# Per-part store semaphores for the three-way bf16 split of keys and queries in the projection phase

A Trainium2 kernel in raw Bass, reviewed for correctness before it was run.

## The reference

~~~python
import numpy as np
import jax
import jax.numpy as jnp
def _softmax(x, axis=-1):
    return jax.nn.softmax(x, axis=axis)
def _gelu(x):
    return jax.nn.gelu(x, approximate=True)
def _silu(x):
    return jax.nn.silu(x)
def _sigmoid(x):
    return jax.nn.sigmoid(x)
def _layernorm(x, axis=-1, eps=1e-05):
    m = jnp.mean(x, axis=axis, keepdims=True)
    v = jnp.var(x, axis=axis, keepdims=True)
    return (x - m) / jnp.sqrt(v + eps)
def _scatter_add(tgt, idx, src, axis=0):
    return tgt.at[idx].add(src)
def _segment_sum(src, seg, n):
    return jax.ops.segment_sum(src, seg, n)
kernel_name = 'mk_adaln_d1_jaxref_r4_19d30b'
def setup_inputs(seed: int=0):
    np.random.seed(seed)
    _w = jnp.asarray
    def _L0_attn_setup():
        import jax, jax.numpy as jnp
        import numpy as np
        import math
        N_HEAD = 16
        HEAD_QKV = 256
        WM_DECAY_LENGTH = 512
        WM_DECAY_RATE = 1.0
        WM_ECHOIC = 16
        def decay_weight_matrix(n):
            dl = WM_DECAY_LENGTH - WM_ECHOIC + 1
            nums = jnp.linspace(0.0, 1.0, dl)
            decay_values = 1.0 - jnp.power(nums, 1.0 / (np.e * WM_DECAY_RATE))
            decay_values = jnp.concatenate([jnp.ones(WM_ECHOIC - 1), decay_values])
            decay_values = decay_values[:n]
            idx = jnp.arange(n)[:, None] - jnp.arange(n)[None, :]
            mat = decay_values[jnp.clip(idx, 0, n - 1)]
            return jnp.tril(mat).astype(jnp.float32)
        key = jax.random.key(seed)
        k1, k2, k3 = jax.random.split(key, 3)
        B, T, C = (2, 512, 256)
        x = jax.random.normal(k1, (B, T, C), dtype=jnp.float32)
        W_attn = jax.random.normal(k2, (C, 3 * HEAD_QKV), dtype=jnp.float32) * (1.0 / math.sqrt(C))
        W_proj = jax.random.normal(k3, (HEAD_QKV, C), dtype=jnp.float32) * (1.0 / math.sqrt(HEAD_QKV))
        return {'x': x, 'W_attn': W_attn, 'W_proj': W_proj}
    _L0_attn_in = _L0_attn_setup()
    def _L0_ffn_setup():
        import jax, jax.numpy as jnp
        import numpy as np
        ALPHA = 1.0
        key = jax.random.key(seed)
        ks = jax.random.split(key, 7)
        B, S, IN, OUT = (8, 2048, 256, 256)
        RANK, DDIM, UDIM = (4, 100, 50)
        return {'hidden_states': jax.random.normal(ks[0], (B, S, IN), dtype=jnp.float32), 'W': jax.random.normal(ks[1], (OUT, IN), dtype=jnp.float32) * 0.02, 'b': jax.random.normal(ks[2], (OUT,), dtype=jnp.float32) * 0.02, 'lora_down': jax.random.normal(ks[3], (RANK, DDIM), dtype=jnp.float32) * 0.1, 'lora_up': jax.random.normal(ks[4], (UDIM, RANK), dtype=jnp.float32) * 0.1, 'down_aux': jax.random.normal(ks[5], (DDIM, IN), dtype=jnp.float32) * 0.03, 'up_aux': jax.random.normal(ks[6], (OUT, UDIM), dtype=jnp.float32) * 0.03}
    _L0_ffn_in = _L0_ffn_setup()
    _L0_c = _w((lambda *s: np.random.randn(*s).astype(np.float32) * 0.05)(1, 256))
    _L0_wmod = _w((lambda *s: np.random.randn(*s).astype(np.float32) * 0.05)(256, 6 * 256) * 256 ** (-0.5))
    _d = {'L0_attn_x': _L0_attn_in['x'], 'L0_attn_W_attn': _L0_attn_in['W_attn'], 'L0_attn_W_proj': _L0_attn_in['W_proj'], 'L0_ffn_W': _L0_ffn_in['W'], 'L0_ffn_b': _L0_ffn_in['b'], 'L0_ffn_lora_down': _L0_ffn_in['lora_down'], 'L0_ffn_lora_up': _L0_ffn_in['lora_up'], 'L0_ffn_down_aux': _L0_ffn_in['down_aux'], 'L0_ffn_up_aux': _L0_ffn_in['up_aux'], 'L0_c': _L0_c, 'L0_wmod': _L0_wmod}
    _x0 = _d['L0_attn_x']
    _d['L0_attn_x'] = jax.random.normal(jax.random.fold_in(jax.random.key(seed), 1), (1, 4096, 256), dtype=_x0.dtype)
    del _x0
    return _d
def reference(L0_attn_x, L0_attn_W_attn, L0_attn_W_proj, L0_ffn_W, L0_ffn_b, L0_ffn_lora_down, L0_ffn_lora_up, L0_ffn_down_aux, L0_ffn_up_aux, L0_c, L0_wmod):
    def _L0_attn_ref(x, W_attn, W_proj):
        import jax, jax.numpy as jnp
        import numpy as np
        import math
        N_HEAD = 16
        HEAD_QKV = 256
        WM_DECAY_LENGTH = 512
        WM_DECAY_RATE = 1.0
        WM_ECHOIC = 16
        def decay_weight_matrix(n):
            dl = WM_DECAY_LENGTH - WM_ECHOIC + 1
            nums = jnp.linspace(0.0, 1.0, dl)
            decay_values = 1.0 - jnp.power(nums, 1.0 / (np.e * WM_DECAY_RATE))
            decay_values = jnp.concatenate([jnp.ones(WM_ECHOIC - 1), decay_values])
            decay_values = decay_values[:n]
            idx = jnp.arange(n)[:, None] - jnp.arange(n)[None, :]
            mat = decay_values[jnp.clip(idx, 0, n - 1)]
            return jnp.tril(mat).astype(jnp.float32)
        B, T, C = x.shape
        hd = HEAD_QKV // N_HEAD
        qkv = x @ W_attn
        q, k, v = jnp.split(qkv, 3, axis=-1)
        q = q.reshape(B, T, N_HEAD, hd).transpose(0, 2, 1, 3)
        k = k.reshape(B, T, N_HEAD, hd).transpose(0, 2, 1, 3)
        v = v.reshape(B, T, N_HEAD, hd).transpose(0, 2, 1, 3)
        att = jnp.einsum('bhqd,bhkd->bhqk', q, k) * (1.0 / math.sqrt(hd))
        causal = jnp.tril(jnp.ones((T, T), dtype=bool))
        att = jnp.where(causal, att, -jnp.inf)
        att = jax.nn.softmax(att, axis=-1)
        att = att * decay_weight_matrix(T)
        y = jnp.einsum('bhqk,bhkd->bhqd', att, v)
        y = y.transpose(0, 2, 1, 3).reshape(B, T, HEAD_QKV)
        return y @ W_proj
    def _L0_ffn_ref(hidden_states, W, b, lora_down, lora_up, down_aux, up_aux):
        import jax, jax.numpy as jnp
        import numpy as np
        ALPHA = 1.0
        lilora_weight = up_aux @ (lora_up @ (lora_down @ down_aux))
        base = jnp.einsum('bsi,oi->bso', hidden_states, W) + b
        delta = jnp.einsum('bsi,oi->bso', hidden_states, lilora_weight)
        return base + ALPHA * delta
    x = L0_attn_x
    mod = (_silu(L0_c) @ L0_wmod).reshape(L0_c.shape[0], 6, 1, -1)
    sa, ca, ga, sb, cb, gb = (mod[:, 0], mod[:, 1], mod[:, 2], mod[:, 3], mod[:, 4], mod[:, 5])
    ga = (2 * (ga >= 0) - 1) * jnp.maximum(jnp.abs(ga), 0.25)
    gb = (2 * (gb >= 0) - 1) * jnp.maximum(jnp.abs(gb), 0.25)
    h = _layernorm(x, axis=-1) * (1 + ca) + sa
    x = x + ga * _L0_attn_ref(h, L0_attn_W_attn, L0_attn_W_proj)
    h = _layernorm(x, axis=-1) * (1 + cb) + sb
    x = x + gb * _L0_ffn_ref(h, L0_ffn_W, L0_ffn_b, L0_ffn_lora_down, L0_ffn_lora_up, L0_ffn_down_aux, L0_ffn_up_aux)
    return x
_drawn_inputs = setup_inputs
def setup_inputs(seed=0):
    import zlib
    import numpy as np
    out = dict(_drawn_inputs(seed))
    spreads = {}
    factors = {'L0_attn_W_attn': 4.512,
     'L0_attn_W_proj': 4.462,
     'L0_ffn_b': 200.0,
     'L0_ffn_lora_down': 8.0,
     'L0_ffn_lora_up': 8.0,
     'L0_ffn_down_aux': 8.0,
     'L0_ffn_up_aux': 8.0,
     'L0_ffn_W': 8.0}
    for name, (base, spread) in spreads.items():
        noise = np.random.default_rng([zlib.crc32(name.encode()), seed]).standard_normal(out[name].shape)
        drawn = base * np.exp(spread * noise) if base else spread * noise
        out[name] = jnp.asarray(drawn.astype(out[name].dtype))
    for name, factor in factors.items():
        out[name] = (out[name] * factor).astype(out[name].dtype)
    return out
~~~

## The kernel before

This version passed the check below.

Parts that the change does not touch are left out, as marked.

~~~python
import concourse.bass as bass
from concourse import mybir
from contextlib import ExitStack
def kernel_body(nc, x, w_attn, w_proj, ffn_wT, ffn_b, lora_downT, lora_upT, down_aux, up_auxT,
                            cond_cols, w_mod, ident_in, causal_in, decay_cols, out):
    fp32 = mybir.dt.float32
    bf16 = mybir.dt.bfloat16
    ALU = mybir.AluOpType
    ACT = mybir.ActivationFunctionType
    AX_X = mybir.AxisListType.X
    P = 128
    T, C = x.shape
    CH = C // P
    NT = T // P
    NH, HD = 16, 16
    PARTS = 3
    PAIRS = [(0, 0), (0, 1), (0, 2), (1, 0), (1, 1), (2, 0)]
    SROWS = len(PAIRS) * HD
    G = 4
    GT = G * P
    NG = NT // G
    EPS = 1e-5
    BANK = 512
    CW = 2 * BANK
    RING = 3
    WIN = 5
    VR = 8
    SCORE_SCALE = -0.25
    SUM_LIMIT = 1e37
    def chunks(i):
        return -(-(i + 1) * P // CW)
    def chunk_keys(i, c):
        n = (i + 1) * P
        return max(0, n - CW * (c + 1)), n - CW * c
    def blocks(i):
        return min(WIN, i + 1)
    def jobs(i):
        nb = blocks(i)
        return [(0, min(3, nb))] + ([(3, nb)] if nb > 3 else [])
    NCMAX = chunks(NT - 1)
    first_multi = min(i for i in range(NT) if chunks(i) > 1)
    chunk_base = [0]
    for i in range(NT):
        chunk_base.append(chunk_base[-1] + NH * chunks(i))
    older_base = [0]
    for i in range(NT):
        older_base.append(older_base[-1] + NH * (chunks(i) - 1))
    jobs_base = [0]
    for i in range(NT):
        jobs_base.append(jobs_base[-1] + len(jobs(i)) * NH)
    class Unit:
        def __init__(self, i, q, s):
            self.i, self.q, self.s = i, q, s
            self.h = q * 3 + s
            self.nc = chunks(i)
            self.buf = (i * NH + s) % RING
            self.jobs = jobs(i)
        def chunk(self, c):
            return self.h * self.nc + (chunk_base[self.i] + c)
        def units(self):
            return self.h + self.i * NH
        def older(self, c):
            return self.h * (self.nc - 1) + (older_base[self.i] + c - 1)
        def place(self, c):
            if self.nc <= 2:
                return (self.i * NH + self.s - c) % RING
            return 0 if c == 0 else 1 + (c - 1) % 2
        def place_free(self, c):
            prev = self.back(1)
            if self.nc == 1:
                n = self.chunk(0) - (RING - 1)
                return None if isinstance(n, int) and n <= 0 else n
            if self.nc == 2:
                return prev.chunk(0) + c
            if c == 0:
                return prev.chunk(0) + 1
            if c <= 2:
                last = max(range(1, prev.nc), key=lambda k: (prev.nc > 2 and k % 2 == c % 2, k))
                return prev.chunk(last) + 1
            return self.chunk(c - 2) + 1
        def slot(self):
            return (self.s - 1) % 3
        def groups_before_reuse(self):
            if isinstance(self.h, int) and self.h < 2:
                return self.i * GROUPS
            return self.q + (self.i * GROUPS + 1 + (self.s - 1) // 3)
        def groups_issued(self):
            if isinstance(self.h, int) and self.h < 2:
                return self.i * GROUPS + self.h
            return self.q + (self.i * GROUPS + (self.s + 2) // 3)
        def all_jobs(self):
            return self.h * len(self.jobs) + jobs_base[self.i]
        def back(self, lag):
            if isinstance(self.q, int):
                h = self.h - lag
                i = self.i
                if h < 0:
                    h, i = h + NH, i - 1
                return Unit(i, h // 3, h % 3) if i >= 0 else None
            s = self.s - lag
            return Unit(self.i, self.q + s // 3, s % 3)
    PEEL = 4
    def tile_units(eng, i, body):
        for h in range(PEEL):
            body(Unit(i, h // 3, h % 3), h)
        with eng.Fori(0, (NH - PEEL) // 3) as k:
            for r in range(3):
                s = PEEL + r
                body(Unit(i, k + s // 3, s % 3), None)
    TLAG = 2
    GROUPS = 1 + (NH - 1) // 3
    def paired(eng, n, body):
        for g in (0, 1):
            body(g, g, 0, g, n - 1 - g)
        with eng.Fori(1, n // 2 - 1) as k:
            for b in range(2):
                body(k * 2 + b, b, k, 2, 2)
        for g in (n - 2, n - 1):
            body(g, g % 2, g // 2, 2, n - 1 - g)
    parts_d = nc.dram_tensor("parts_d", [PARTS, 2, C, T], bf16, kind="Internal").ap()
    v_d = nc.dram_tensor("v_d", [T, C], fp32, kind="Internal").ap()
    y_d = nc.dram_tensor("y_d", [T, C], fp32, kind="Internal").ap()
    x_tiles = x.rearrange("(t p) c -> p t c", p=P)
    v_tiles = v_d.rearrange("(t p) c -> p t c", p=P)
    y_tiles = y_d.rearrange("(t p) c -> p t c", p=P)
    out_tiles = out.rearrange("(t p) c -> p t c", p=P)
    ctx = ExitStack()
    with ctx:
        def sb(name, shape, dt, scope=ctx):
            return scope.enter_context(nc.sbuf_tensor(name, shape, dt))
        def sem(name):
            return ctx.enter_context(nc.semaphore(name))
        k_stack = sb("k_stack", [SROWS, NH, T], bf16)
        ident = sb("ident", [P, P], fp32)
        ident_b = sb("ident_b", [P, P], bf16)
        causal = sb("causal", [P, P], bf16)
        wp_g = sb("wp_g", [P, CH, C], fp32)
        wf_g = sb("wf_g", [P, CH, C], fp32)
        f_bias = sb("f_bias", [P, C], fp32)
        eps_t = sb("eps_t", [P, 1], fp32)
        cond_loaded = sem("cond_loaded")
        wm_loaded = sem("wm_loaded")
        wa_loaded = sem("wa_loaded")
        aux_loaded = sem("aux_loaded")
        x_loaded = [sem(f"x_loaded{b}") for b in range(2)]
        v_step = sem("v_step")
        a_step = sem("a_step")
        pe_step = sem("pe_step")
        stat6_done = sem("stat6_done")
        stats_ready = sem("stats_ready")
        std_ready = sem("std_ready")
        rstd_done = sem("rstd_done")
        xn_ready = sem("xn_ready")
        xnT_ready = sem("xnT_ready")
        hT_by_act = sem("hT_by_act")
        hT_by_dve = sem("hT_by_dve")
        kq_ready = sem("kq_ready")
        v_ready = sem("v_ready")
        kq_out = sem("kq_out")
        v_out = sem("v_out")
        high_ready = sem("high_ready")
        rest1_ready = sem("rest1_ready")
        mid_ready = sem("mid_ready")
        low_ready = sem("low_ready")
        parts_stored = [sem(f"parts_stored{b}") for b in range(2)]
        v_stored = [sem(f"v_stored{b}") for b in range(2)]
        k_loaded = sem("k_loaded")
        s1 = ExitStack()
        with s1:
            w0 = sb("w0", [P, 9 * CH * C], fp32, s1)
            wmod_t = w0[:, 0:6 * CH * C].rearrange("p (h n) -> p h n", h=CH)
            wa = w0[:, 6 * CH * C:].rearrange("p (h n) -> p h n", h=CH)
            wa_f = w0[:, 0:3 * CH * C].rearrange("p (h n) -> p h n", h=CH)
            hT_odd = w0[:, 3 * CH * C:3 * CH * C + CH * GT].rearrange("p (h t) -> p h t", h=CH)
            v_sb = w0[:, 6 * CH * C:6 * CH * C + G * C].rearrange("p (t c) -> p t c", t=G)
            ld_t = sb("ld_t", [100, 4], fp32, s1)
            lu_t = sb("lu_t", [4, 50], fp32, s1)
            da_t = sb("da_t", [100, C], fp32, s1)
            ua_t = sb("ua_t", [50, C], fp32, s1)
            b_row = sb("b_row", [1, C], fp32, s1)
            ones_t = sb("ones_t", [P, P], fp32, s1)
            cnd = sb("cnd", [P, CH], fp32, s1)
            sil = sb("sil", [P, CH], fp32, s1)
            tmp_c = sb("tmp_c", [P, CH], fp32, s1)
            kq32 = sb("kq32", [P, 2, 4, GT], fp32, s1)
            sil_bc = kq32[:, 0, 0, 0:CH * P].rearrange("p (h n) -> p h n", h=CH)
            sh_a = kq32[:, 0, 1, 0:CH * P].rearrange("p (h n) -> p h n", h=CH)
            mod_c = sb("mod_c", [P, 4, CH], fp32, s1)
            gates = sb("gates", [P, 2, C], fp32, s1)
            kq_bias = sb("kq_bias", [P, 4], fp32, s1)
            v_bias = sb("v_bias", [P, C], fp32, s1)
            a2_t = sb("a2_t", [4, C], fp32, s1)
            a3_t = sb("a3_t", [50, C], fp32, s1)
            xs = sb("xs", [P, 2, G, C], fp32, s1)
            sh_b = xs[:, 0, 0, :].rearrange("p (h n) -> p h n", h=CH)
            gsign = xs[:, 0, 2:4, :]
            xn = sb("xn", [P, G, C], fp32, s1)
            st6 = sb("st6", [P, 2, G, 6], fp32, s1)
            mv = sb("mv", [P, 2, G, 2], fp32, s1)
            sd = sb("sd", [P, 2, G], fp32, s1)
            rsd = sb("rsd", [P, 2, G], fp32, s1)
            hT = [sb("hT", [P, CH, GT], fp32, s1)[:], hT_odd]
            part = [sb(f"part{n}", [P, 4, GT], bf16, s1) for n in range(PARTS)]
            pt_ps = s1.enter_context(nc.psum_tensor("pt_ps", [P, CH, GT], fp32))
            kq_ps = s1.enter_context(nc.psum_tensor("kq_ps", [P, 4, GT], fp32))
            v_ps = s1.enter_context(nc.psum_tensor("v_ps", [P, G, C], fp32))
            w_ps = kq_ps
            KQ_OFF = [C, C + P, 0, P]
            SHIFT_A, SCALE_A, SHIFT_B, SCALE_B = range(4)
            MOD_OF = [0, 1, 3, 4]
            wa_d = w_attn.rearrange("(h p) n -> p h n", p=P)
            PE_MOD, PE_GATES, PE_BIAS, PE_A2, PE_A3, PE_LW, PE_FB = range(1, 8)
            V_EPS, V_SIL, V_SH, V_BIAS, V_A2, V_A3, V_WF = 2, 7, 10, 20, 21, 22, 30
            block = s1.enter_context(nc.Block())
            @block.sync
            def _(sp):
                sp.dma_start(cnd[:], cond_cols).then_inc(cond_loaded, 16)
                sp.dma_start(wmod_t, w_mod.rearrange("(h p) n -> p h n", p=P)).then_inc(wm_loaded, 16)
                def load_x(g, b):
                    sp.dma_start(xs[:, b], x_tiles[:, bass.ds(g * G, G), :]).then_inc(x_loaded[b], 16)
                load_x(0, 0)
                for dst, src in ((ident[:], ident_in), (wa, wa_d)):
                    sp.dma_start(dst, src).then_inc(wa_loaded, 16)
                load_x(1, 1)
                for dst, src in ((wp_g[:], w_proj.rearrange("(h p) n -> p h n", p=P)),
                                 (wf_g[:], ffn_wT.rearrange("(h p) n -> p h n", p=P)),
                                 (ld_t[:], lora_downT), (lu_t[:], lora_upT), (da_t[:], down_aux),
                                 (ua_t[:], up_auxT), (b_row[:], ffn_b), (causal[:], causal_in)):
                    sp.dma_start(dst, src).then_inc(aux_loaded, 16)
                sp.wait_ge(xn_ready, 1)
                load_x(2, 0)
                def body(g, b, k, first, last):
                    tok = bass.ds(g * GT, GT)
                    if g + 3 < NG:
                        sp.wait_ge(xn_ready, g + 2)
                        load_x(g + 3, 1 - b)
                    for n, ready in ((0, high_ready), (None, v_out), (1, mid_ready), (2, low_ready)):
                        sp.wait_ge(ready, g + 1)
                        if n is None:
                            sp.dma_start(v_tiles[:, bass.ds(g * G, G), :], v_sb).then_inc(v_stored[b], 16)
                            continue
                        for kq in range(2):
                            sp.dma_start(parts_d[n, kq].rearrange("(m p) t -> p m t", p=P)[:, :, tok],
                                         part[n][:, 2 * kq:2 * kq + 2, :]).then_inc(parts_stored[b], 16)
                    sp.wait_ge(parts_stored[b], (k + 1) * 96)
                    for j, (_, kp) in enumerate(PAIRS):
                        sp.dma_start(k_stack[HD * j:HD * (j + 1), :, tok],
                                     parts_d[kp, 0, :, tok].rearrange("(h d) t -> d h t", d=HD)).then_inc(k_loaded, 16)
                for g in range(NG):
                    body(g, g % 2, g // 2, min(g, 2), min(NG - 1 - g, 2))
                sp.wait_ge(k_loaded, 16 * len(PAIRS) * NG)
                for b in range(2):
                    sp.wait_ge(v_stored[b], 16 * (NG // 2))
            @block.scalar
            def _(act):
                act.wait_ge(cond_loaded, 16)
                nc.scalar.activation(tmp_c[:], cnd[:], ACT.Exp, scale=-1.0).then_inc(a_step, 1)
                act.wait_ge(v_step, V_EPS)
                def std(g, b):
                    act.wait_ge(stats_ready, g + 1)
                    nc.scalar.activation(sd[:, b, :], mv[:, b, :, 1], ACT.Sqrt, bias=eps_t[:, 0:1]).then_inc(std_ready, 1)
                def half_hT(g, b):
                    act.wait_ge(xnT_ready, g + 1)
                    nc.scalar.copy(hT[b][:, 0, :], pt_ps[:, 0, :]).then_inc(hT_by_act, 1)
                std(0, 0)
                half_hT(0, 0)
                std(1, 1)
                def body(g, b, k, first, last):
                    if first >= 2:
                        act.wait_ge(low_ready, g - 1)
                    elif first == 0:
                        act.wait_ge(v_step, V_BIAS)
                    for m in range(4):
                        act.wait_ge(kq_ready, g * 4 + (m + 1))
                        nc.scalar.activation(kq32[:, b, m, :], kq_ps[:, m, :], ACT.Identity, bias=kq_bias[:, m:m + 1]
                                             ).then_inc(kq_out, 1)
                    if last >= 1:
                        if first >= 1:
                            act.wait_ge(v_ready, g)
                        half_hT(g + 1, 1 - b)
                    if first >= 1:
                        act.wait_ge(parts_stored[1 - b], (k + b) * 96)
                    act.wait_ge(kq_out, g * 4 + 4)
                    nc.scalar.copy(part[0][:], kq32[:, b]).then_inc(high_ready, 1)
                    if last >= 2:
                        std(g + 2, b)
                    act.wait_ge(rest1_ready, g + 1)
                    nc.scalar.copy(part[1][:], kq32[:, b]).then_inc(mid_ready, 1)
                paired(act, NG, body)
            @block.gpsimd
            def _(pool):
                def body(g, b, k, first, last):
                    pool.wait_ge(mid_ready, g + 1)
                    nc.gpsimd.tensor_tensor(part[2][:], kq32[:, b], part[1][:], ALU.subtract).then_inc(low_ready, 1)
                paired(pool, NG, body)
            steps = [0]
            @block.vector
            def _(dve):
                def step(ins):
                    steps[0] += 1
                    ins.then_inc(v_step, 1)
                    return steps[0]
                def serial(ins):
                    dve.wait_ge(v_step, step(ins))
                step(nc.vector.memset(ones_t[:], 1.0))
                serial(nc.vector.memset(eps_t[:], EPS))
                assert steps[0] == V_EPS
                dve.wait_ge(a_step, 1)
                serial(nc.vector.tensor_scalar_add(tmp_c[:], tmp_c[:], 1.0))
                serial(nc.vector.reciprocal(tmp_c[:], tmp_c[:]))
                serial(nc.vector.tensor_tensor(sil[:], cnd[:], tmp_c[:], ALU.mult))
                for cc in range(CH):
                    n = step(nc.vector.tensor_scalar(sil_bc[:, cc, :], ones_t[:], sil[:, cc:cc + 1], None, ALU.mult))
                assert n == V_SIL
                def stats(g, b, k):
                    dve.wait_ge(x_loaded[b], (k + 1) * 16)
                    for t in range(G):
                        last = nc.vector.bn_stats(st6[:, b, t, :], xs[:, b, t, :])
                    last.then_inc(stat6_done, 1)
                def means(g, b):
                    for t in range(G):
                        last = nc.vector.bn_aggr(mv[:, b, t, :], st6[:, b, t, :])
                    last.then_inc(stats_ready, 1)
                def normalise(g, b):
                    dve.wait_ge(std_ready, g + 1)
                    nc.vector.reciprocal(rsd[:, b, :], sd[:, b, :]).then_inc(rstd_done, 1)
                    dve.wait_ge(rstd_done, g + 1)
                    for t in range(G):
                        last = nc.vector.tensor_scalar(xn[:, t, :], xs[:, b, t, :], mv[:, b, t, 0:1],
                                                       rsd[:, b, t:t + 1], ALU.subtract, ALU.mult)
                    last.then_inc(xn_ready, 1)
                def half_hT(g, b):
                    dve.wait_ge(xnT_ready, g + 1)
                    nc.vector.tensor_copy(hT[b][:, 1, :], pt_ps[:, 1, :]).then_inc(hT_by_dve, 1)
                stats(0, 0, 0)
                dve.wait_ge(stat6_done, 1)
                means(0, 0)
                dve.wait_ge(stats_ready, 1)
                normalise(0, 0)
                dve.wait_ge(pe_step, PE_MOD)
                serial(nc.vector.tensor_copy(mod_c[:], w_ps[:, 2, 0:8].rearrange("p (v h) -> p v h", h=CH)))
                for cc in range(CH):
                    n = step(nc.vector.tensor_scalar(sh_a[:, cc, :], ones_t[:], mod_c[:, SHIFT_A, cc:cc + 1], None, ALU.mult))
                assert n == V_SH
                for v in (SCALE_A, SCALE_B):
                    serial(nc.vector.tensor_scalar_add(mod_c[:, v, :], mod_c[:, v, :], 1.0))
                dve.wait_ge(pe_step, PE_GATES)
                step(nc.vector.tensor_copy(gates[:].rearrange("p a c -> p (a c)"), w_ps[:, 0, :]))
                dve.wait_ge(wa_loaded, 32)
                for cc in range(CH):
                    step(nc.vector.tensor_scalar(wa_f[:, cc, 0:C], wa[:, cc, 0:C], mod_c[:, SCALE_A, cc:cc + 1],
                                                 SCORE_SCALE, ALU.mult, ALU.mult))
                    step(nc.vector.tensor_scalar(wa_f[:, cc, C:3 * C], wa[:, cc, C:3 * C],
                                                 mod_c[:, SCALE_A, cc:cc + 1], None, ALU.mult))
                half_hT(0, 0)
                stats(1, 1, 0)
                dve.wait_ge(stat6_done, 2)
                means(1, 1)
                dve.wait_ge(pe_step, PE_BIAS)
                step(nc.vector.tensor_copy(kq_bias[:, 0:2], w_ps[:, 2, 0:2]))
                step(nc.vector.tensor_scalar(kq_bias[:, 2:4], w_ps[:, 2, 2:4], SCORE_SCALE, None, ALU.mult))
                serial(nc.vector.tensor_copy(v_bias[:], w_ps[:, 1, 0:C]))
                assert steps[0] == V_BIAS
                def body(g, b, k, first, last):
                    if last >= 1:
                        dve.wait_ge(xnT_ready, g + 1)
                        dve.wait_ge(stats_ready, g + 2)
                        normalise(g + 1, 1 - b)
                    if last >= 2:
                        stats(g + 2, b, k + 1)
                    if last >= 1:
                        if first >= 1:
                            dve.wait_ge(v_ready, g)
                        if last >= 2:
                            dve.wait_ge(stat6_done, g + 3)
                        half_hT(g + 1, 1 - b)
                    if last >= 2:
                        means(g + 2, b)
                    dve.wait_ge(high_ready, g + 1)
                    nc.vector.tensor_tensor(kq32[:, b], kq32[:, b], part[0][:], ALU.subtract).then_inc(rest1_ready, 1)
                    dve.wait_ge(v_ready, g + 1)
                    if first >= 1:
                        dve.wait_ge(v_stored[1 - b], (k + b) * 16)
                    nc.vector.tensor_tensor(v_sb, v_ps[:], v_bias[:].unsqueeze(1).to_broadcast([P, G, C]),
                                            ALU.add).then_inc(v_out, 1)
                paired(dve, NG, body)
                dve.wait_ge(pe_step, PE_A2)
                assert step(nc.vector.tensor_copy(a2_t[:], w_ps[0:4, 3, 0:C])) == V_A2
                dve.wait_ge(pe_step, PE_A3)
                assert step(nc.vector.tensor_copy(a3_t[:], w_ps[0:50, 3, 0:C])) == V_A3
                g2 = gates[:].rearrange("p a c -> p (a c)")
                s2 = gsign.rearrange("p a c -> p (a c)")
                serial(nc.vector.tensor_scalar(s2, g2, 0.0, 2.0, ALU.is_ge, ALU.mult))
                serial(nc.vector.tensor_scalar_add(s2, s2, -1.0))
                serial(nc.vector.tensor_tensor(g2, g2, s2, ALU.mult))
                serial(nc.vector.scalar_tensor_tensor(g2, g2, 0.25, s2, ALU.max, ALU.mult))
                for cc in range(CH):
                    step(nc.vector.tensor_scalar(sh_b[:, cc, :], ones_t[:], mod_c[:, SHIFT_B, cc:cc + 1], None, ALU.mult))
                dve.wait_ge(pe_step, PE_LW)
                for cc in range(CH):
                    serial(nc.vector.tensor_tensor(wf_g[:, cc, :], wf_g[:, cc, :], w_ps[:, 3, C * cc:C * (cc + 1)], ALU.add))
                assert steps[0] == V_WF
                dve.wait_ge(pe_step, PE_FB)
                for cc in range(CH):
                    step(nc.vector.tensor_tensor(wp_g[:, cc, :], wp_g[:, cc, :], gates[:, 0, :], ALU.mult))
                    step(nc.vector.scalar_tensor_tensor(wf_g[:, cc, :], wf_g[:, cc, :], mod_c[:, SCALE_B, cc:cc + 1],
                                                        gates[:, 1, :], ALU.mult, ALU.mult))
                step(nc.vector.tensor_tensor(f_bias[:], w_ps[:, 0, 0:C], gates[:, 1, :], ALU.mult))
                serial(nc.vector.tensor_copy(ident_b[:], ident[:]))
            @block.tensor
            def _(pe):
                def transposes(g):
                    pe.wait_ge(xn_ready, g + 1)
                    for t in range(G):
                        for cc in range(CH):
                            last = nc.tensor.transpose(pt_ps[:, cc, P * t:P * (t + 1)], xn[:, t, P * cc:P * (cc + 1)], ident[:])
                    last.then_inc(xnT_ready, 1)
                pe.wait_ge(wm_loaded, 16)
                pe.wait_ge(v_step, V_SIL)
                for a, v in enumerate(MOD_OF):
                    for hf in range(CH):
                        for cc in range(CH):
                            last = nc.tensor.matmul(w_ps[:, 2, 2 * a + hf:2 * a + hf + 1],
                                                    wmod_t[:, cc, C * v + P * hf:C * v + P * (hf + 1)],
                                                    sil[:, cc:cc + 1], start=(cc == 0), stop=(cc == CH - 1))
                last.then_inc(pe_step, 1)
                for a, v in ((0, 2), (1, 5)):
                    for cc in range(CH):
                        last = nc.tensor.matmul(w_ps[:, 0, C * a:C * (a + 1)], sil_bc[:, cc, :],
                                                wmod_t[:, cc, C * v:C * (v + 1)], start=(cc == 0), stop=(cc == CH - 1))
                last.then_inc(pe_step, 1)
                pe.wait_ge(wa_loaded, 32)
                transposes(0)
                pe.wait_ge(v_step, V_SH)
                for m in range(4):
                    for cc in range(CH):
                        nc.tensor.matmul(w_ps[:, 2, m:m + 1], wa[:, cc, KQ_OFF[m]:KQ_OFF[m] + P],
                                         mod_c[:, SHIFT_A, cc:cc + 1], start=(cc == 0), stop=(cc == CH - 1))
                for cc in range(CH):
                    last = nc.tensor.matmul(w_ps[:, 1, 0:C], sh_a[:, cc, :], wa[:, cc, 2 * C:3 * C],
                                            start=(cc == 0), stop=(cc == CH - 1))
                last.then_inc(pe_step, 1)
                pe.wait_ge(v_step, V_BIAS)
                def body(g, b, k, first, last):
                    pe.wait_ge(hT_by_act, g + 1)
                    pe.wait_ge(hT_by_dve, g + 1)
                    for m in range(4):
                        if first >= 1:
                            pe.wait_ge(kq_out, g * 4 + (m - 3))
                        for cc in range(CH):
                            mm = nc.tensor.matmul(kq_ps[:, m, :], wa_f[:, cc, KQ_OFF[m]:KQ_OFF[m] + P], hT[b][:, cc, :],
                                                  start=(cc == 0), stop=(cc == CH - 1))
                        mm.then_inc(kq_ready, 1)
                    if last >= 1:
                        transposes(g + 1)
                    if first >= 1:
                        pe.wait_ge(v_out, g)
                    for t in range(G):
                        for cc in range(CH):
                            mm = nc.tensor.matmul(v_ps[:, t, :], hT[b][:, cc, P * t:P * (t + 1)], wa_f[:, cc, 2 * C:3 * C],
                                                  start=(cc == 0), stop=(cc == CH - 1))
                    mm.then_inc(v_ready, 1)
                paired(pe, NG, body)
                pe.wait_ge(kq_out, 4 * NG)
                pe.wait_ge(aux_loaded, 128)
                nc.tensor.matmul(w_ps[0:4, 3, 0:C], ld_t[:], da_t[:], start=True, stop=True).then_inc(pe_step, 1)
                pe.wait_ge(v_step, V_A2)
                nc.tensor.matmul(w_ps[0:50, 3, 0:C], lu_t[:], a2_t[:], start=True, stop=True).then_inc(pe_step, 1)
                pe.wait_ge(v_step, V_A3)
# ... lines 470 to 478 left out
        def attention(full):
# ... lines 480 to 502 left out
            with s2:
# ... lines 504 to 510 left out
                TC = 32
# ... lines 512 to 523 left out
                s_ps = s2.enter_context(nc.psum_tensor(tag + "s_ps", [P, RING, CW], fp32))
                t_ps = s2.enter_context(nc.psum_tensor(tag + "t_ps", [P, 2, BANK], fp32))
# ... lines 526 to 613 left out
                def _(pe):
                    def body(u, peeled):
# ... lines 616 to 628 left out
                        SPLIT = 2
# ... lines 630 to 660 left out
                @block.scalar
                def _(act):
                    def exponential(u, c):
                        k0, k1 = chunk_keys(u.i, c)
                        b = u.place(c)
                        if full:
                            act.wait_ge(max_ready, u.chunk(c) + 1)
                        elif c == 0:
                            act.wait_ge(max_ready, u.units() + 1)
                        else:
                            act.wait_ge(older_ready, u.older(c) + 1)
                        par = u.i % 2
                        cm = c if full else 0
                        dst = src = s_ps[:, b, 0:k1 - k0]
                        if c == 0:
                            old = u.back(RING)
                            if old is not None:
                                act.wait_ge(job_ready, old.all_jobs() + len(old.jobs))
                            dst = probs[:, u.buf, 0:k1 - k0]
                        nc.scalar.activation(dst, src, ACT.Exp, bias=negmax[:, par, u.h, cm:cm + 1], scale=-1.0,
                                             accum_out=sums[:, par, u.h, c:c + 1]).then_inc(exp_done, 1)
                    def weights(i):
                        act.wait_ge(spread_ready, i + 1 - first_multi)
                        n = chunks(i)
                        nc.scalar.activation(weight[:, :, 0:n], spread[:, :, 0:n], ACT.Exp).then_inc(weight_ready, 1)
# ... lines 686 to 690 left out
                    for i in range(NT):
                        tile_units(act, i, body)
                    if full:
                        weights(NT - 1)
                @block.gpsimd
                def _(pool):
                    nc.gpsimd.memset(vstage0[:], 0.0).then_inc(zeroed, 1)
                    nc.gpsimd.memset(vstage[:], 0.0).then_inc(zeroed, 1)
                    pool.wait_ge(zeroed, 2)
                    def stage(i, q, heads):
                        nb = blocks(i)
# ... lines 702 to 711 left out
                    def last_group(i):
                        pool.wait_ge(group_done, GROUPS * i + GROUPS - 1)
                        stage(i, GROUPS - 2, 3)
                    def body(u, peeled):
                        if peeled == 0 and u.i > 0:
                            last_group(u.i - 1)
                        if peeled == 1:
                            if u.i % 2 == 0:
                                pool.wait_ge(vals_loaded[(u.i // 2) % 2], 16 * (u.i // 4 + 1))
                            stage(u.i, 0, 1)
                        if peeled is None and u.s == 1:
                            k = u.q - 1
                            pool.wait_ge(group_done, k + (GROUPS * u.i + 1))
                            stage(u.i, k, 3)
                    for i in range(NT):
                        tile_units(pool, i, body)
                    last_group(NT - 1)
                tsteps = [0]
# ... lines 730 to 851 left out
        NB = NT // B3
# ... lines 853 to 870 left out
        with s3:
# ... lines 872 to 883 left out
            yT_ps = s3.enter_context(nc.psum_tensor("yT_ps", [P, 2, B3, CH, P], fp32))
            at_ps = s3.enter_context(nc.psum_tensor("at_ps", [P, 2, B3, C], fp32))
            nT_ps = s3.enter_context(nc.psum_tensor("nT_ps", [P, 2, B3, CH, P], fp32))
            ff_ps = s3.enter_context(nc.psum_tensor("ff_ps", [P, 2, B3, C], fp32))
            block = s3.enter_context(nc.Block())
            DEPTH = 3
            HEAD = DEPTH + 1
# ... lines 891 to 969 left out
            @block.scalar
            def _(act):
                def copy_y(batch):
                    m, b, _, _ = batch
                    act.wait_ge(yT_ready, m + 1)
                    if reused(batch):
                        act.wait_ge(att_ready, m - 1)
                    nc.scalar.copy(yT[:, b], yT_ps[:, b]).then_inc(yT_out, 1)
                def deviation(batch):
                    m, b, _, _ = batch
                    act.wait_ge(var_ready, m + 1)
                    if reused(batch):
                        act.wait_ge(inv_done, m - 1)
                    nc.scalar.activation(sd3[:, b, :], mv3[:, b, :, 1], ACT.Sqrt, bias=eps_t[:, 0:1]).then_inc(dev_ready, 1)
                def copy_n(batch):
                    m, b, _, _ = batch
                    act.wait_ge(nT_ready, m + 1)
                    if reused(batch):
                        act.wait_ge(ff_ready, m - 1)
                    nc.scalar.copy(nT[:, b], nT_ps[:, b]).then_inc(nT_out, 1)
                def body(at):
                    for work, lag in ((copy_y, 0), (deviation, 1), (copy_n, 2)):
                        if at(lag) is not None:
                            work(at(lag))
                pipeline(act, body)
            @block.gpsimd
            def _(pool):
                def add_bias(batch):
                    m, b, _, _ = batch
                    pool.wait_ge(x2_done, m + 1)
                    if reused(batch):
                        pool.wait_ge(o_ready, m - 1)
                    nc.gpsimd.tensor_tensor(x2b[:, b], x2[:, b], f_bias[:].unsqueeze(1).to_broadcast([P, B3, C]),
                                            ALU.add).then_inc(biased, 1)
                def body(at):
                    if at(1) is not None:
                        add_bias(at(1))
                pipeline(pool, body)
            @block.vector
            def _(dve):
# ... lines 1010 to 1050 left out
def kernel(**inputs):
# ... lines 1052 to 1057 left out
    P, WIN, LENGTH, ECHOIC = 128, 5, 512, 16
# ... lines 1059 to 1077 left out
    for name, v in ins.items():
        v = _np.ascontiguousarray(v)
        arrays[f"{name}_dram"] = v
        args.append(nc.dram_tensor(f"{name}_dram", v.shape, _mybir.dt.from_np(v.dtype), kind="ExternalInput").ap())
    out = nc.dram_tensor("out_dram", ins["x"].shape, _mybir.dt.float32, kind="ExternalOutput").ap()
# ... lines 1083 to 1086 left out
~~~

## The change

The projection phase splits each group's keys and queries into high, mid and low bf16 parts, and stores each part to DRAM. One pair of semaphores counted all six stores of a group, so the scalar engine could not start the next high part until the last low part had landed. The change gives every part its own pair of semaphores. Each writer then waits only for the stores, and any other reader, of the buffer it is about to overwrite, so that consecutive groups overlap more.

~~~diff
--- before.py
+++ after.py
@@ -161,9 +161,9 @@
         high_ready = sem("high_ready")
         rest1_ready = sem("rest1_ready")
         mid_ready = sem("mid_ready")
         low_ready = sem("low_ready")
-        parts_stored = [sem(f"parts_stored{b}") for b in range(2)]
+        part_stored = [[sem(f"{name}_stored{b}") for b in range(2)] for name in ("high", "mid", "low")]
         v_stored = [sem(f"v_stored{b}") for b in range(2)]
         k_loaded = sem("k_loaded")
         s1 = ExitStack()
         with s1:
@@ -240,10 +240,11 @@
                             sp.dma_start(v_tiles[:, bass.ds(g * G, G), :], v_sb).then_inc(v_stored[b], 16)
                             continue
                         for kq in range(2):
                             sp.dma_start(parts_d[n, kq].rearrange("(m p) t -> p m t", p=P)[:, :, tok],
-                                         part[n][:, 2 * kq:2 * kq + 2, :]).then_inc(parts_stored[b], 16)
-                    sp.wait_ge(parts_stored[b], (k + 1) * 96)
+                                         part[n][:, 2 * kq:2 * kq + 2, :]).then_inc(part_stored[n][b], 16)
+                    for n in range(PARTS):
+                        sp.wait_ge(part_stored[n][b], (k + 1) * 32)
                     for j, (_, kp) in enumerate(PAIRS):
                         sp.dma_start(k_stack[HD * j:HD * (j + 1), :, tok],
                                      parts_d[kp, 0, :, tok].rearrange("(h d) t -> d h t", d=HD)).then_inc(k_loaded, 16)
                 for g in range(NG):
@@ -278,20 +279,25 @@
                         if first >= 1:
                             act.wait_ge(v_ready, g)
                         half_hT(g + 1, 1 - b)
                     if first >= 1:
-                        act.wait_ge(parts_stored[1 - b], (k + b) * 96)
+                        act.wait_ge(part_stored[0][1 - b], (k + b) * 32)
                     act.wait_ge(kq_out, g * 4 + 4)
                     nc.scalar.copy(part[0][:], kq32[:, b]).then_inc(high_ready, 1)
                     if last >= 2:
                         std(g + 2, b)
                     act.wait_ge(rest1_ready, g + 1)
+                    if first >= 1:
+                        act.wait_ge(part_stored[1][1 - b], (k + b) * 32)
+                        act.wait_ge(low_ready, g)
                     nc.scalar.copy(part[1][:], kq32[:, b]).then_inc(mid_ready, 1)
                 paired(act, NG, body)
             @block.gpsimd
             def _(pool):
                 def body(g, b, k, first, last):
                     pool.wait_ge(mid_ready, g + 1)
+                    if first >= 1:
+                        pool.wait_ge(part_stored[2][1 - b], (k + b) * 32)
                     nc.gpsimd.tensor_tensor(part[2][:], kq32[:, b], part[1][:], ALU.subtract).then_inc(low_ready, 1)
                 paired(pool, NG, body)
             steps = [0]
             @block.vector
~~~

## The check

The check is the build for the chip, then a run in the instruction-level simulator with its race detector on. The run must end, and the outputs must be finite and agree with the reference within bounds. The ways it can end:

A. it passes
B. a data race: two accesses to the same memory (SBUF, PSUM or DRAM) that nothing orders, a PSUM bank conflict among them
C. a semaphore race: a wait that different increments can meet, or an increment or clear that is not ordered with a wait and can change what the wait sees
D. deadlock or hang: instructions wait on each other for ever, whether the build finds the cycle, the simulator stops, or the run times out
E. NaN or inf turns up in an output or on the way
F. wrong values: finite, but they differ from the reference by more than the check allows
G. a read of memory that was never written or still holds another tile's data, or an access out of bounds
H. the build refuses the kernel: no space, an operand or instruction that the hardware rules do not allow, or a check of the builder such as low-precision accumulation
I. the chip stops the program with an error

## The review, before the run

The sizes are T = 4096, GT = 512 and NG = 8. `paired` peels g = 0, 1, runs k = 1, 2 in the loop, and peels g = 6, 7. The risk is that the old wait for 96 covered three buffers at once and also implied that the low part of group g-1 was finished. Every ordering it implied must now come from another line.

**Counts.** Each group issues two DMAs per part, so `part_stored[n][b]` gains 32 per group of its parity.
- At group g = 2k+b the predecessor has parity 1-b. If b = 0, it is the k-th group of its parity; if b = 1, it is the (k+1)-th. Both are `(k + b) * 32`.
- Examples: g = 1 waits for 32 on parity 0, g = 2 for 32 on parity 1, g = 7 (k = 3) for 128 on parity 0.
- SP waits for `(k + 1) * 32` on each of the three parts before it reads `parts_d`. That is the same total of 96, so the `k_stack` loads stay ordered after the writes.

**part[0].** ACT writes it. The DMA and the DVE `rest1` subtraction read it. The DMA is covered by `part_stored[0][1 - b]`. The DVE read of group g-1 is covered because ACT passed `act.wait_ge(rest1_ready, g + 1)` in its previous trip.

**part[1].** ACT writes it. The DMA and the Pool subtraction read it. The DMA is covered by `part_stored[1][1 - b]`. The Pool read used to be covered only through the low stores, and is now covered by `act.wait_ge(low_ready, g)`, which means groups 0 to g-1 are done. Without that line there would be a race; it is present and its count is right.

**part[2].** Pool writes it and only the DMA reads it. Pool now waits on `part_stored[2][1 - b]` itself. This is needed, since ACT no longer provides that ordering.

**kq32.** ACT refills half b at group g after `act.wait_ge(low_ready, g - 1)`, so Pool has finished group g-2. ACT's high copy and DVE's in-place subtraction of group g may now run beside Pool's low of group g-1. They touch the other half of `kq32` and other part buffers.

**Other state.**
- `hT` is protected by `v_ready`, and `v_sb` by `v_stored`.
- `sd` and `mv` are protected by `stats_ready`, `std_ready` and DVE's own waits. For `std(g+2)`, `stats_ready` reaches g+3 only after DVE waited for the reciprocal of group g.
- The PSUM banks are guarded by `kq_out`, `v_out` and the `hT_by_*` waits. None of these depended on the removed wait.

**Semaphore races.** The next increment of a waited part semaphore always needs a later action of the waiting engine. Group g+1's high store needs `high_ready` g+2, its mid store `mid_ready` g+2, and its low store `low_ready` g+2. So no later DMA can fill a count early. The Trainium skill's DMA page says that an intermediate count shows nothing about which bytes have landed; every wait here is on the full total of the DMAs issued so far.

**Deadlock.** Each new wait on ACT or Pool names an event of group g-1 that the old wait already required, at the same point or earlier. Pool's low of g-1 needs `mid_ready` g from ACT's previous trip. SP's mid store of g-1 also needs `v_out` g, from DVE's trip g-1, which needs nothing from ACT's trip g. No cycle appears.

**Build.** Four more semaphores make about 34 in this phase, against the 256 on the core, of which some are reserved. Their names are distinct. Waits such as `(k + b) * 32` and `g` have forms already used inside the same loop. No shown line still names `parts_stored`; the omitted lines cannot be read, but the end of SP's program leaves no need for it there. Shapes, dtypes and numerics do not change.

The place that deserves the least trust is the mid-part reuse in ACT, where two different readers must both be drained. Both are.

A 94%, B 2%, C 1%, D 1%, E 0%, F 0.5%, G 0.5%, H 1%, I 0%.

Forecast: A

## The result

The version passed the check.

## An earlier try

An earlier version of this change failed with a data race:

~~~text
RaceCondition: Single-core race (core 0)
WRITE(part1) without proper synchronization with prior op READ(part1) which is Pool instruction #6, but this WRITE is only synchronized with Pool instructions through #4.
Prior Instruction I-409 :  PL TensorTensor wait:S[mid_ready]>=1 out=[dt.bfloat16@part2_set:[[2048, 128], [1, 2048]]] in=[dt.float32@kq32_set:[[4096, 128], [1, 2048]], dt.bfloat16@part1_set:[[2048, 128], [1, 2048]]] op=AluOpType.subtract  update:S[low_ready]++1
Current Instruction I-287 : ACT TensorCopy wait:S[mid_stored0]>=32 out=[dt.bfloat16@part1_set:[[2048, 128], [1, 2048]]] in=[dt.float32@kq32_set+2048:[[4096, 128], [1, 2048]]]  update:S[mid_ready]++1
~~~

From that version to this one:

~~~diff
--- before.py
+++ after.py
@@ -282,18 +282,19 @@
                     if first >= 1:
                         act.wait_ge(part_stored[0][1 - b], (k + b) * 32)
                     act.wait_ge(kq_out, g * 4 + 4)
                     nc.scalar.copy(part[0][:], kq32[:, b]).then_inc(high_ready, 1)
                     if last >= 2:
                         std(g + 2, b)
                     act.wait_ge(rest1_ready, g + 1)
                     if first >= 1:
                         act.wait_ge(part_stored[1][1 - b], (k + b) * 32)
+                        act.wait_ge(low_ready, g)
                     nc.scalar.copy(part[1][:], kq32[:, b]).then_inc(mid_ready, 1)
                 paired(act, NG, body)
             @block.gpsimd
             def _(pool):
                 def body(g, b, k, first, last):
                     pool.wait_ge(mid_ready, g + 1)
                     if first >= 1:
                         pool.wait_ge(part_stored[2][1 - b], (k + b) * 32)
                     nc.gpsimd.tensor_tensor(part[2][:], kq32[:, b], part[1][:], ALU.subtract).then_inc(low_ready, 1)
~~~

## Why

The version passed, and the earlier try printed above, which lacks only one wait, failed. The pair decides the riskiest place, `part[1]`.

**`part[1]`: one writer, two independent readers.** ACT writes it with `nc.scalar.copy(part[1][:], kq32[:, b]).then_inc(mid_ready, 1)`. Both SP's mid store and Pool's subtraction are released by `mid_ready`, and neither waits for the other. A landed store therefore says nothing about Pool.

The old wait, `act.wait_ge(parts_stored[1 - b], (k + b) * 96)`, covered Pool without naming it. The count of 96 included the low stores, and SP issues those only after `low_ready`, which Pool raises when it has finished reading. Splitting the count cut that path.

The tool message can be placed by its counts. The Pool read waits for `S[mid_ready]>=1`, which is g = 0. The ACT write waits for `S[mid_stored0]>=32` and reads the upper half of `kq32`, so 1-b = 0 and `(k + b)` = 1, which is g = 1. The mid store of g = 0 had landed, but Pool's read of g = 0 was not ordered.

The added `act.wait_ge(low_ready, g)` names that reader. At g = 1 it waits for 1, Pool's g = 0. At every trip it covers groups 0 to g-1. A target of `g - 1` would leave the same race (not run). A target of `g + 1` would hang (not run): ACT's mid copy of g would wait for Pool's low of g, which waits for that very copy through `mid_ready`.

**`part[2]`: the wait moved to another engine.** ACT used to hold back its high copy, and with it the mid copy and Pool's subtraction, until the low stores of the previous group had landed. Now ACT has no wait on those stores, so Pool does: `pool.wait_ge(part_stored[2][1 - b], (k + b) * 32)`. Without it, Pool could overwrite `part[2]` under the previous group's store (not run).

**`part[0]`.** The DMA reader is covered by `act.wait_ge(part_stored[0][1 - b], (k + b) * 32)`. The DVE reader of group g-1 is covered by `act.wait_ge(rest1_ready, g + 1)` in ACT's previous trip.

**`kq32`.** ACT refills half b after `act.wait_ge(low_ready, g - 1)`, so Pool has left group g-2. With the new wait at the mid copy this one is already met, because trip g-1 waited for the same value.

**Counts.** Each part gets two stores per group, hence 32 per group of its parity. SP's `sp.wait_ge(part_stored[n][b], (k + 1) * 32)` over three parts adds up to the old 96, so the `k_stack` loads still follow all six stores. Leaving 96 on one of these semaphores would hang SP at g = 0, where only 32 has been issued (not run).

Separate semaphores are not only tidier. The Trainium skill's "DMA: Bandwidth & Descriptors" warns that DMAs in flight on one semaphore can fill each other's count. Waiting for 32 or 64 on the shared one would not single out the high or mid stores. Here the next increment of each waited part semaphore needs a later action of the waiting engine, so each of these waits is exact.

**What is not settled.** No run shows the version without Pool's wait, nor how much overlap was gained. The parts left out cannot be read, though the pass covers what the run executed of them.

## On a chip

The pass says nothing of speed: Pool's low subtraction may now run beside DVE's `rest1` subtraction, and both are two-input SBUF operations, which by the Trainium skill's "SBUF — State Buffer" contend for a shared port under an exclusive lock, so part of the intended overlap may be lost. No chip run or timing is shown; this rests on that page and on the code.

## The review in hindsight

The forecast was right. The step that decided it is in the `part[1]` paragraph: "The Pool read used to be covered only through the low stores, and is now covered by `act.wait_ge(low_ready, g)`", followed by "Without that line there would be a race; it is present and its count is right." The earlier try confirms this exactly: with that line missing, the tool named Pool's read of part1 against ACT's write.

What led there was listing every reader of each buffer, not only the DMA that the split semaphore counts, and asking what the count of 96 had implied beyond the stores themselves. The same question found why Pool needs its own wait for `part[2]`.

The deadlock argument also holds: each new wait on ACT or Pool asks for an event of group g-1 that ACT used to require before its high copy of g, and SP's three waits ask for the same six stores as its old one. No real flaw was found.

## What to carry to other kernels

When one combined wait is split into finer ones, first write down everything the old count implied, including accesses by engines it does not name. For each buffer, list all its readers and see that each is covered before the next write: two readers released by the same semaphore, neither of which waits for the other, do not order each other, so there a landed DMA store does not show that a compute engine has finished reading. To wait for a part of the DMAs in flight, give that part its own semaphore rather than an intermediate count of a shared one, and check that no later DMA can raise it before the wait is met.
